# A change to a kernel

A Trainium2 kernel in raw Bass. Each change is traced through the code before it is run; then its result is given, and at the end why.

## The inputs

From the reference program:

~~~python
kernel_name = 'mk_xattn_ffn_d1_seqx_r4_30f332'
~~~

The reference program's inputs, by name, type and shape:

~~~text
x: float32 [8, 100, 256]
ctx_1024: float32 [8, 361, 256]
L0_xattn_Wq: float32 [256, 256]
L0_xattn_bq: float32 [256]
L0_xattn_Wk: float32 [256, 256]
L0_xattn_bk: float32 [256]
L0_xattn_Wv: float32 [256, 256]
L0_xattn_bv: float32 [256]
L0_xattn_Wo: float32 [256, 256]
L0_xattn_bo: float32 [256]
L0_ffn_router_w: float32 [256, 8]
L0_ffn_expert_bias: float32 [8]
L0_ffn_w1: float32 [8, 256, 256]
L0_ffn_w2: float32 [8, 256, 256]
L0_ffn_w3: float32 [8, 256, 256]
L0_ffn_sw1: float32 [256, 256]
L0_ffn_sw2: float32 [256, 256]
L0_ffn_sw3: float32 [256, 256]
~~~

## The kernel

This version passes the check below. Parts that the changes do not touch are left out, as marked.

~~~python
from contextlib import ExitStack
from typing import Any, NamedTuple
import numpy as np
import concourse.bass as bass
from concourse import mybir
F32 = mybir.dt.float32
F32R = mybir.dt.float32r
BF16 = mybir.dt.bfloat16
I32 = mybir.dt.int32
U32 = mybir.dt.uint32
ACT = mybir.ActivationFunctionType
ALU = mybir.AluOpType
AX_X = mybir.AxisListType.X
P = 128
BANK = 512
EPS = 1e-5
PARTS = 3
RUNS = [(0, 3, 0), (1, 3, 48), (2, 1, 99)]
# ... lines 19 to 28 left out
def at(n):
    return Step(n // 2, n % 2)
# ... lines 31 to 34 left out
def wait_count(eng, sem, count):
    if isinstance(count, int) and count <= 0:
        return
    eng.wait_ge(sem, count)
def xattn_ffn(nc, x, ctx_in, wq, bq, wk, bk, wv, bv, wo, bo, router_w, expert_bias,
              w1, w2, w3, sw1, sw2, sw3, out):
    B, SQ, D = x.shape
    SK = ctx_in.shape[1]
    H = 16
    HD = D // H
    E, _, F = w1.shape
    KC = D // P
    FC = F // P
    TC = (SK + P - 1) // P
# ... lines 49 to 51 left out
    HG = 4
    G = H // HG
    GQ = HG * SQ
    COPIES = sum(k for _, k, _ in RUNS)
    ROWS = COPIES * HD + PARTS
    ONES = 96
    NT = B * SQ
    HALF = NT // 2
    HB = B // 2
    HM = H // KC
    SCALE = HD ** -0.5
    S_BANKS = TC
    TOPK = 2
# ... lines 65 to 67 left out
    UP = KC * 2 * F
# ... lines 69 to 72 left out
    with ExitStack() as ctx:
        def place(offset, name, shape, dt=F32):
            return nc.alloc_sbuf_tensor_at(name, shape, dt, offset=offset)
# ... lines 76 to 85 left out
        def sem(name):
            return ctx.enter_context(nc.semaphore(name))
# ... lines 88 to 95 left out
        xnT = place(early, "xnT", [P, KC, NT])
        qf = place(early + 4 * KC * NT, "qf", [P, KC, NT])
        qr = place(early + 8 * KC * NT, "qr", [P, KC, NT])
        qp = place(early + 12 * KC * NT, "qp", [P, PARTS, KC, NT], BF16)
        early += 12 * KC * NT + 2 * PARTS * KC * NT
        wkv_sb = place(early, "wkv_sb", [P, 2, KC, D])
        wq_sb = place(early + 8 * KC * D, "wq_sb", [P, KC, D])
        bv_wide = place(early + 12 * KC * D, "bv_wide", [P, KC, SQ])
# ... lines 104 to 109 stand in the diff
        part_at = take(4 * (4 * KC * D + 4 * KC * SKP))
        wkv_part = [place(part_at + i * 8 * KC * D, f"wkv_part{i}", [P, 2, KC, D], F32R) for i in range(2)]
        ct_at = part_at + 16 * KC * D
        ct_part = [[place(ct_at + (2 * i + j) * 4 * KC * SKP, f"ct_part{i}_{j}", [P, KC, SKP], F32R) for j in range(2)]
# ... lines 114 to 129 left out
        kr = place(kr_at, "kr", [P, KC, SK])
        kp = place(kr_at + 2912, "kp", [P, KC, PARTS, SK], BF16)
# ... lines 132 to 142 left out
        identb = sb("identb", [P, P], BF16)
        half_neg = sb("half_neg", [P, B])
        wo_sb = sb("wo_sb", [P, KC, D])
        bq_col = sb("bq_col", [P, KC])
# ... lines 147 to 152 left out
        x_all = sb("x_all", [SQ, B, D])
# ... lines 154 to 160 left out
        mp = [sb(f"mp{i}", [SQ, PARTS, HM], BF16) for i in range(2)]
# ... lines 162 to 213 left out
        k_dram = [nc.dram_tensor(f"k_parts{i}", [KC, HM, HD, PARTS, SK], BF16, kind="Internal").ap() for i in range(3)]
        bank = [ctx.enter_context(nc.psum_tensor(f"bank{i}", [P, BANK], F32)) for i in range(8)]
        s_bank = bank[0:3]
        o_bank = bank[3]
        m_bank = bank[4:6]
        MID = range(5, 13)
# ... lines 220 to 227 stand in the diff
                   (bank[4][:, 0:SQ], bank[4][:, SQ:2 * SQ]),
                   (bank[6][:, 0:SQ], bank[6][:, SQ:2 * SQ])]
        logits_bank = [bank[6][0:E, 0:HALF], bank[5][0:E, 0:2 * SQ], bank[7][0:E, 0:2 * SQ]]
        lg_bank = [bank[5][0:SQ, 256:256 + 6 * E], bank[7][0:SQ, 256:256 + 2 * E]]
        rank_bank = [bank[3][0:SQ, 0:6 * E], bank[7][0:SQ, 320:320 + 2 * E]]
# ... lines 233 to 241 left out
        s_ident = sem("ident_ready")
        s_const = sem("consts_ready")
        s_kones = sem("k_stack_ones")
        s_noshift = sem("shift_rows_zeroed")
# ... lines 246 to 249 left out
        d_x = sem("x_in")
        d_wkv = [sem("wk_in"), sem("wv_in")]
        d_wq = sem("wq_in")
# ... lines 253 to 255 left out
        s_wkv_lo = sem("wkv_lo_ready")
        s_vec = sem("vector_chain")
        s_gp = sem("pool_chain")
# ... lines 259 to 261 left out
        s_xt_mm = sem("xn_transposed")
        s_xt = sem("xnT_ready")
        s_q_mm = sem("q_projected")
# ... lines 265 to 270 stand in the diff
        s_ct_hi = sem("ctxT_hi_ready")
        s_ct_lo = sem("ctxT_lo_ready")
        s_k_mm = sem("k_projected")
        s_k_ev = sem("k_evacuated")
        s_v_mm = sem("v_projected")
        s_v_ev = sem("v_evacuated")
        s_kp = sem("k_parts_ready")
        d_k = [sem(f"k_parts_stored_m{m}") for m in range(KC)]
        d_kst = [[sem(f"k_stack{i}_in_m{m}") for m in range(KC)] for i in range(2)]
        s_bv = sem("bv_spread")
        s_bias_mm = sem("bv_times_wo_done")
        s_bias = sem("output_bias_ready")
# ... lines 283 to 286 left out
        s_mt_ev = sem("shift_evacuated")
# ... lines 288 to 348 left out
        ROUTE = [range(B - 2), range(B - 2, B)]
# ... lines 350 to 357 left out
        def half_batches(half):
            return range(half * HB, half * HB + HB)
        def tokens(part, c, first, last):
            half = first // HALF
            return xT_part[half][part][:, c, first - half * HALF:last - half * HALF]
# ... lines 363 to 368 stand in the diff
            down = [t[:, i, 2 * UP:EW].rearrange("p (c k n) -> p c k n", c=FC, k=2) for t in (w, raw)]
            return ((w[:, i, 0:UP], w[:, i, UP:2 * UP], raw[:, i, UP:2 * UP]),
                    (down[0][:, :, 0, :], down[0][:, :, 1, :], down[1][:, :, 1, :]))
        @block.sync
        def _(sp):
            def load_ctx(b):
                wait_count(sp, s_ct_mm, KC * (b.n - 1))
                sp.dma_start(cx[b.odd][:, 0:TC - 1, :], row(ctx_in, b.n)[0:(TC - 1) * P, :].rearrange(
                    "(c p) d -> p c d", p=P)).then_inc(d_cx[b.odd], 16)
# ... lines 378 to 384 stand in the diff
                if b.n >= 2:
                    sp.wait_ge(s_s_mm, TC * (G * (b.n - 2) + G // KC * (m + 1)))
                    sp.sem_inc(s_apart, 1)
                for _, parts, first in RUNS:
                    sp.dma_start(kst[b.odd][first:first + parts * HD, m * HM:(m + 1) * HM, 0:SK],
                                 k_dram[b.n % 3][m][:, :, 0:parts, :].rearrange("h d k t -> (d k) h t")
                                 ).then_inc(d_kst[b.odd][m], 16)
            def store_q(half, m):
                cols = slice(half * HALF, (half + 1) * HALF)
                sp.wait_ge(s_qp, KC * half + m + 1)
# ... lines 395 to 405 stand in the diff
                    sp.wait_ge(s_wkv_lo, 2)
                    sp.wait_ge(s_bias, 1)
                    sp.wait_ge(d_q[1], 16 * KC)
                elif e < 5:
                    sp.wait_ge(s_s_mm, TC * G * HB)
                elif e == 5:
                    sp.wait_ge(s_ct_mm, KC * B)
                    sp.wait_ge(s_kp, KC * B)
                elif e < E:
                    sp.wait_ge(s_s_mm, TC * G * (B - E + e + 1))
# ... lines 416 to 418 left out
                first, second, third = (sw1, sw3, sw2) if e == E else (w1[e], w3[e], w2[e])
                for dst, w in ((up_raw[:, :, 0, :], first), (up_raw[:, :, 1, :], second), (down_raw[:, :, 1, :], third)):
                    sp.dma_start(dst, w.rearrange("(c p) n -> p c n", p=P)).then_inc(d_w[e], 16)
            def store_rows(batches):
                first, last = batches[0], batches[-1] + 1
# ... lines 424 to 430 stand in the diff
            sp.dma_start(wkv_sb[:, 1, :, :], wv.rearrange("(c p) n -> p c n", p=P)).then_inc(d_wkv[1], 16)
            sp.dma_start(wq_sb[:, :, :], wq.rearrange("(c p) n -> p c n", p=P)).then_inc(d_wq, 16)
            sp.dma_start(bq_col[:, :], bq.rearrange("(c p) -> p c", p=P), allow_slow_non_contiguous=True).then_inc(d_bias, 16)
            sp.dma_start(bk_col[:, :], bk.rearrange("(c p) -> p c", p=P), allow_slow_non_contiguous=True).then_inc(d_bias, 16)
            load_ctx(at(1))
# ... lines 436 to 438 left out
            sp.dma_start(rw_sb[:, :, :], router_w.rearrange("(c p) e -> p c e", p=P)).then_inc(d_late, 16)
            sp.dma_start(eb_row[:, :], expert_bias.partition_broadcast(SQ)).then_inc(d_late, 16)
# ... lines 441 to 464 stand in the diff
                if i.n + 3 < B:
                    for m in range(KC):
# ... lines 467 to 472 stand in the diff
            store_rows(LN2[0])
            store_rows(LN2[1])
# ... lines 475 to 484 left out
            for b in range(B):
                sp.wait_ge(s_acc, b + 1)
                sp.dma_start(out[b], x_all[:, b, :]).then_inc(d_out, 16)
            sp.wait_ge(d_out, 16 * B)
        @block.gpsimd
        def _(gp):
            gp.memset(ident[:, :], 0.0).then_inc(s_ones, 1)
            gp.memset(identb[:, :], 0.0).then_inc(s_ones, 1)
            gp.wait_ge(s_ones, 2)
            for t in (ident, identb):
                gp.affine_select(out=t[:, :], in_=t[:, :], compare_op=ALU.not_equal, fill=1.0, base=0,
                                 pattern=[[-1, P]], channel_multiplier=1).then_inc(s_ident, 1)
            gp.memset(half_neg[:, :], -0.5).then_inc(s_gp, 1)
            pair_of_ones = float(np.array([0x3F803F80], np.uint32).view(np.float32)[0])
            for i in range(2):
                gp.memset(kst[i][:, :, SK:SKP], 0.0).then_inc(s_kones, 1)
            gp.wait_ge(s_kones, 2)
            for i in range(2):
# ... lines 503 to 511 stand in the diff
                gp.tensor_tensor(rstd[:, cols], var_eps[:, cols], half_neg[0:SQ, cols], ALU.pow).then_inc(s_rstd, 1)
            gp.wait_ge(s_gp, 1)
            for half in range(2):
                rstd_of(half + 1, half_batches(half))
            gp.wait_ge(s_const, 4)
            for i in range(2):
                v = vaug[i][:, TC - 1, :, :].rearrange("p h d -> p (h d)")
                gp.affine_select(out=v, in_=v, compare_op=ALU.is_ge, fill=0.0, base=LAST - 1,
                                 pattern=[[0, 2 * D]], channel_multiplier=-1).then_inc(s_gp, 1)
# ... lines 521 to 525 left out
            gp.wait_ge(s_rconst, 1)
            gp.affine_select(out=earlier[:, :], in_=earlier[:, :], compare_op=ALU.is_gt, fill=0.0, base=0,
# ... lines 528 to 543 stand in the diff
                for n, (upper, lower, raw) in enumerate(weight_parts(e)):
                    wait_count(gp, s_mp, shifts + n if shifts else 0)
# ... lines 546 to 548 left out
                    ins = gp.tensor_tensor(lower, raw, upper.bitcast(F32), ALU.subtract)
                ins.then_inc(s_w, 1)
# ... lines 551 to 584 left out
                if r + XG < BLOCKS:
                    gather(r + XG)
# ... lines 587 to 595 stand in the diff
            def xn_transposed(half):
                cols = slice(half * HALF, (half + 1) * HALF)
                for c in range(KC):
                    act.wait_ge(s_xt_mm, KC * half + c + 1)
                    act.activation(xnT[:, c, cols], bank[2 * half + c][:, 0:HALF], ACT.Copy).then_inc(s_xt, 1)
            def query(half):
# ... lines 602 to 616 stand in the diff
                act.wait_ge(s_v_mm, 2 * b.n + 1)
                act.activation(vaug[b.odd][:, 0:TC - 1, :, HD:2 * HD],
                               g_bank[0][:, 0:(TC - 1) * D].rearrange("p (c h d) -> p c h d", h=H, d=HD),
                               ACT.Copy).then_inc(s_v_ev, 1)
                act.wait_ge(s_v_mm, 2 * b.n + 2)
                act.activation(vaug[b.odd][0:LAST, TC - 1, :, HD:2 * HD],
                               g_bank[1][0:LAST, 0:D].rearrange("p (h d) -> p h d", d=HD),
                               ACT.Copy).then_inc(s_v_ev, 1)
# ... lines 625 to 631 stand in the diff
                    act.wait_ge(s_s_mm, TC * (G * b.n + g) + n + 1)
                    act.activation(probs[g % 2][:, c, :], s_bank[c][:, 0:GQ], ACT.Exp, scale=SCALE).then_inc(s_exp, 1)
                    if n == 1 and evacuate_next:
                        evacuate_shift(b.plus(1), 0)
            def evacuate_sums(b):
                act.wait_ge(s_pv, G * (b.n + 1) + PV0)
                act.activation(sums[:, :], o_bank[:, 0:G * SQ], ACT.Copy).then_inc(s_sums, 1)
            def evacuate_heads(b):
                act.wait_ge(s_ht_mm, b.n + 1)
                act.activation(headsT[:, :, :], g_bank[0][:, 0:KC * SQ].rearrange("p (c q) -> p c q", c=KC),
                               ACT.Copy).then_inc(s_ht, 1)
            def weights_hi(e):
                act.wait_ge(d_w[e], 48)
                for upper, _, raw in weight_parts(e):
                    ins = act.activation(upper, raw, ACT.Copy)
                ins.then_inc(s_w_hi_act, 1)
            def xn2_hi(n):
                cols = (X2[n][0] * SQ, (X2[n][-1] + 1) * SQ)
                act.wait_ge(s_x2_mm, n + 1)
                for c in range(KC):
                    ins = act.activation(tokens(0, c, *cols), x2_bank[n][c], ACT.Copy)
                ins.then_inc(s_x2_hi, 1)
            def logits_transposed(n):
                cols = (slice(0, HALF), slice(HALF, (B - 2) * SQ), slice((B - 2) * SQ, NT))[n]
# ... lines 656 to 666 left out
            def hidden_hi(u):
# ... lines 668 to 670 left out
                act.activation(hTb[u % 2][0][:, :, 0:rows],
                               ht_bank[u % 2][:, 0:FC * P].rearrange("p (c t) -> p c t", c=FC)[:, :, 0:rows],
                               ACT.Copy).then_inc(s_hhi, 1)
            def rows_hi(r):
                act.wait_ge(s_tx, r + 1)
                wait_count(act, s_up, FRONT + r - XB + 1)
                act.activation(xTb[r % XB][0][:, :, :], xt_bank[r % 2][:, 0:KC * P].rearrange("p (c t) -> p c t", c=KC),
                               ACT.Copy).then_inc(s_xhi, 1)
            def down_lo(u):
                if units[u][0]:
# ... lines 681 to 686 stand in the diff
                act.activation(wkv_part[0][:, i, :, :], wkv_sb[:, i, :, :], ACT.Copy).then_inc(s_wkv_hi, 1)
            act.wait_ge(d_bias, 32)
# ... lines 689 to 703 stand in the diff
                if project:
                    ctx_hi(i.plus(3))
                if i.n == B - 2:
                    xn2_hi(0)
# ... lines 708 to 714 stand in the diff
                    if g == 0 and project:
                        for m in range(KC):
                            evacuate_k(i.plus(3), m)
# ... lines 718 to 730 left out
            act.activation(rw_part[0][:, :, :], rw_sb[:, :, :], ACT.Copy).then_inc(s_rw_hi, 1)
# ... lines 732 to 750 left out
            act.activation(idsT[:, :], ids_bank, ACT.Copy).then_inc(s_ids, 1)
# ... lines 752 to 763 left out
        def _(pe):
            def ctx_transposes(b):
                pe.wait_ge(d_cx[b.odd], 32 * (b.pair + 1))
                wait_count(pe, s_m_rd, H * (b.n - 2))
                for c in range(KC):
                    for t in range(TC):
                        mm = pe.transpose(m_bank[c][:, t * P:(t + 1) * P], cx[b.odd][:, t, c * P:(c + 1) * P], ident[:, :])
                    mm.then_inc(s_ct_mm, 1)
# ... lines 772 to 780 stand in the diff
                        mm = pe.matmul(g_bank[m][:, 0:SKE], wkv_part[wi][:, 0, c, m * P:(m + 1) * P],
                                       ct_part[b.odd][ci][:, c, 0:SKE], start=(n == 0), stop=(n == KC * len(PASSES) - 1))
                        n += 1
                mm.then_inc(s_k_mm, 1)
# ... lines 785 to 795 stand in the diff
                        for ci, wi in PASSES:
                            mm = pe.matmul(dst, ct_part[b.odd][ci][:, c, t * P:(t + 1) * P], wkv_part[wi][:, 1, c, :],
                                           start=(n == 0), stop=(n == KC * len(PASSES) - 1))
                            n += 1
                    if t >= TC - 2:
                        mm.then_inc(s_v_mm, 1)
            def max_scores(b, h, banks=max_banks):
                if banks[h] in banks[:h]:
                    last = max(k for k in range(h) if banks[k] == banks[h])
                    pe.wait_ge(s_m_rd, H * b.n + last + 1)
                pe.matmul(bank[banks[h]][0:SQ, 0:SK], queries(b, 0, ROWS, h), kst[b.odd][0:ROWS, h, 0:SK],
# ... lines 807 to 816 stand in the diff
                pe.wait_ge(s_exp, TC * (G * b.n + g - 1) + chunk_order(g - 1).index(c) + 1 + EXP0)
                for j in range(HG):
                    h = HG * g + j
                    mm = pe.matmul(s_bank[c][:, j * SQ:(j + 1) * SQ], kst[b.odd][0:ROWS, h, c * P:(c + 1) * P],
                                   queries(b, 0, ROWS, h), start=True, stop=True)
                mm.then_inc(s_s_mm, 1)
            def context(b, g):
                for n, c in enumerate(chunk_order(g)):
                    pe.wait_ge(s_exp, TC * (G * b.n + g) + n + 1 + EXP0)
# ... lines 826 to 842 left out
            def attn_out(b):
                pe.wait_ge(s_ht, b.n + 1)
                for c in range(KC):
                    mm = pe.matmul(g_bank[0][0:SQ, 0:D], headsT[:, c, :], wo_sb[:, c, :], start=(c == 0), stop=(c == KC - 1))
# ... lines 847 to 853 stand in the diff
                    for j, b in enumerate(half_batches(half)):
# ... lines 855 to 902 stand in the diff
                    pe.wait_ge(s_m_rd, H * (B - 1))
                if n == 1:
                    pe.wait_ge(s_m_rd, H * B)
# ... lines 906 to 913 left out
            def logits_of(n):
                cols = ((0, HALF), (HALF, (B - 2) * SQ), ((B - 2) * SQ, NT))[n]
# ... lines 916 to 928 left out
            def iteration(i, project=True, maxima=True, before=True, ahead=2):
# ... lines 930 to 936 left out
                for g in range(G):
                    if g % (G // KC) == 0:
                        pe.wait_ge(s_mt_ev, KC * i.n + g // (G // KC) + 1)
                    def maximum(j):
                        h = HG * g + j
# ... lines 942 to 949 stand in the diff
                            else:
                                pe.wait_ge(s_v_ev, 2 * (i.n + 2))
                        if maxima:
                            max_scores(i.plus(1), h)
                    if g == 0:
                        for n in range(TC):
                            if n == TC - 1:
                                pe.wait_ge(s_mt_ev, KC * (i.n + 1))
                            scores(i, g, n)
                        if project:
                            pe.wait_ge(s_ct_lo, KC * (i.n + 4))
# ... lines 961 to 1043 left out
            def ids(n):
                pe.wait_ge(s_onehot, n + 1)
                first, last = ROUTE[n][0] * TOPK, (ROUTE[n][-1] + 1) * TOPK
# ... lines 1047 to 1064 left out
            def up(u, expert=None):
# ... lines 1066 to 1074 left out
                for c in range(KC):
                    for wi, xi in PASSES:
                        xs = xTb[i % XB][xi][:, c, :] if routed else tokens(xi, c, i * SQ, (i + 1) * SQ)
                        first = wi * UP + c * 2 * F
# ... lines 1079 to 1090 left out
            def down(u, expert=None):
# ... lines 1092 to 1097 left out
                for c in range(FC):
                    first = 2 * UP + c * 2 * D
                    pe.matmul(dst[0:rows, 0:2 * D], hTb[u % 2][0][:, c, 0:rows], w[:, first:first + 2 * D],
                              start=(c == 0), stop=False)
                for c in range(FC):
                    first = 2 * UP + c * 2 * D
# ... lines 1104 to 1145 left out
        def _(ve):
            chain = [0]
            def link(ins):
                chain[0] += 1
                ins.then_inc(s_vec, 1)
                ve.wait_ge(s_vec, chain[0])
            ve.sem_inc(s_o_ev, O0)
            for i in range(2):
                ve.memset(cx[i][:, TC - 1, :], 0.0).then_inc(s_const, 1)
            for i in range(2):
                ve.memset(vaug[i][:, :, :, :], 1.0).then_inc(s_const, 1)
            ve.memset(earlier[:, :], 1.0).then_inc(s_rconst, 1)
            ve.memset(ones[:, :], 1.0)
# ... lines 1159 to 1164 stand in the diff
            def var_and_eps(batches):
                first, last = batches[0], batches[-1]
                for b in batches:
                    ins = row_stats(b)
                link(ins)
                for b in batches:
                    ins = ve.bn_aggr(mv[:, b, :], stats[:, b, :])
                link(ins)
                ve.tensor_scalar(var_eps[:, first:last + 1], mv[:, first:last + 1, 1], EPS, None, ALU.add).then_inc(s_var, 1)
            def normalise_x(ready, round_, batches):
                ve.wait_ge(s_rstd, round_)
                for b in batches:
                    ve.tensor_scalar(xn[:, b, :], x_all[:, b, :], mv[:, b, 0:1], rstd[:, b:b + 1],
                                     ALU.subtract, ALU.mult).then_inc(ready, 1)
            def cut_query(half):
                cols = slice(half * HALF, (half + 1) * HALF)
                for m in range(KC):
                    ve.wait_ge(s_qf, KC * half + m + 1)
                    link(ve.tensor_tensor(qr[:, m, cols], qf[:, m, cols], qp[:, 0, m, cols], ALU.subtract))
                    link(ve.tensor_copy(qp[:, 1, m, cols], qr[:, m, cols]))
                    ve.tensor_tensor(qp[:, 2, m, cols], qr[:, m, cols], qp[:, 1, m, cols], ALU.subtract).then_inc(s_qp, 1)
            def ctx_lo(b):
                for c in range(KC):
                    ve.wait_ge(s_ct_hi, KC * b.n + c + 1)
                    ve.tensor_tensor(ct_part[b.odd][1][:, c, :], m_bank[c][:, 0:SKP],
                                     ct_part[b.odd][0][:, c, :].bitcast(F32), ALU.subtract).then_inc(s_ct_lo, 1)
# ... lines 1191 to 1221 left out
            def normalise(b):
# ... lines 1223 to 1226 left out
                ve.tensor_tensor(heads_q[:, :, :], both[:, :, HD:2 * HD],
                                 rden[:, :].unsqueeze(2).to_broadcast([SQ, H, HD]), ALU.mult).then_inc(s_norm, 1)
            def add_attn_out(b):
                ve.wait_ge(s_o_mm, b.n + 1)
                row = x_all[:, bass.ds(b.n, 1), :].rearrange("q a d -> q (a d)")
                ve.tensor_tensor(row, g_bank[0][0:SQ, 0:D], row, ALU.add).then_inc(s_o_ev, 1)
            def weights_lo(i):
# ... lines 1234 to 1240 stand in the diff
            weights_lo(0)
# ... lines 1242 to 1258 stand in the diff
                    ctx_lo(i.plus(3))
                if maxima:
                    maxima_and_shifts(i.plus(1), before)
                elif before:
                    normalise(i.plus(-1))
            def xn2_lo(n):
                cols = (X2[n][0] * SQ, (X2[n][-1] + 1) * SQ)
                ve.wait_ge(s_x2_hi, n + 1)
                for c in range(KC):
                    ins = ve.tensor_tensor(tokens(1, c, *cols), x2_bank[n][c], tokens(0, c, *cols).bitcast(F32),
                                           ALU.subtract)
                ins.then_inc(s_x2_lo, 1)
            def router_constants():
                ve.wait_ge(d_late, 16 * LATE)
                ve.wait_ge(s_rw_hi, 1)
                ve.tensor_tensor(rw_part[1][:, :, :], rw_sb[:, :, :], rw_part[0][:, :, :].bitcast(F32),
                                 ALU.subtract).then_inc(s_rw_lo, 1)
# ... lines 1276 to 1282 left out
                link(ve.tensor_scalar(run_i[:, :], part_i[:, :], VB - 1, None, ALU.bitwise_and))
                link(ve.tensor_copy(run_of[:, :], run_i[:, :]))
                ve.tensor_scalar(same_v[:, :], count_f[:, 0:VB], run_of[:, 0:1], float(-FAR), ALU.is_equal, ALU.mult)
                link(ve.tensor_scalar(before_v[:, :], count_f[:, 0:VB], run_of[:, 0:1], None, ALU.is_lt))
                ve.tensor_tensor(before_v[:, :], before_v[:, :], same_v[:, :], ALU.add)
# ... lines 1288 to 1293 stand in the diff
            var_and_eps(LN2[0])
            iteration(at(3))
            normalise_x(s_xn2, 3, LN2[0])
            iteration(at(4))
            ve.wait_ge(s_o_ev, HB + O0)
# ... lines 1299 to 1325 left out
            def top_of(n):
                for b in ROUTE[n]:
                    ins = ve.max(top8[:, b, :], biased[:, b, :])
                link(ins)
                for b in ROUTE[n]:
                    ins = ve.max_index(top8_i[:, b, :], top8[:, b, :], biased[:, b, :])
                link(ins)
            def choose(n):
                for b in ROUTE[n]:
                    ins = ve.tensor_tensor(is12[:, b, :, :], count_f[0:SQ, 0:E].unsqueeze(1).to_broadcast([SQ, TOPK, E]),
# ... lines 1336 to 1339 left out
            def slots_of(n):
                many = len(ROUTE[n])
                ve.wait_ge(s_rank_mm, n + 1)
                for k in range(TOPK):
                    ins = ve.tensor_tensor(picked[:, span(n), k, :], rank_bank[n].rearrange("q (b e) -> q b e", e=E),
# ... lines 1345 to 1352 left out
            def onehots(n):
                first, last = ROUTE[n][0] * TOPK, (ROUTE[n][-1] + 1) * TOPK
# ... lines 1355 to 1364 left out
                for k in range(2):
                    ins = ve.tensor_tensor(block_onehot[:, first:last, k, :], block_hit[:, 0:many, :],
# ... lines 1367 to 1369 left out
            def gates_of(n):
                for k in range(TOPK):
                    ins = ve.tensor_tensor(picked[:, span(n), k, :], is12[:, span(n), k, :], score[:, span(n), :], ALU.mult)
# ... lines 1373 to 1415 left out
            def weights_lo_of(e):
                ve.wait_ge(s_w_hi_act, e - 5)
                for upper, lower, raw in weight_parts(e):
                    ins = ve.tensor_tensor(lower, raw, upper.bitcast(F32), ALU.subtract)
# ... lines 1420 to 1499 left out
~~~

## The check

Each version is built for the chip and then run in the instruction-level simulator with its race detector on. The run must end, and the outputs must be finite and agree with the reference within bounds. A version can fail by a data race, a semaphore race, a deadlock, NaN or inf, wrong values, a read of memory that it has not written, or a refusal by the build. The simulator fills memory that was never written with NaN and refuses most reads of bytes that still belong to an earlier tile. The race detector takes semaphore waits and drains, with what follows from them, as order. Queue order serves between TensorE's matmuls and transposes, except in the row-tile case below; on another engine it does not order a compute instruction's write after an earlier compute instruction's read, whatever the distance. It also counts as data races, when nothing orders them, two engines on one PSUM bank and 32-partition quadrant, reads included; two matmuls from different row tiles of one tiling mode into one bank and quadrant; and two Pool instructions in which different Q7 cores both read or both write the same 16 partitions, the cores being counted from each operand's start partition. A wait on an engine's compute instruction covers its earlier compute instructions. Most reads of SBUF or PSUM bytes last written under another tensor's name are refused, padding included.

## Change 1, to the kernel above

~~~diff
--- before.py
+++ after.py
@@ -104,6 +104,8 @@
         bo_rows = place(early + 12 * KC * D + 4 * KC * SQ, "bo_rows", [SQ, D])
         middle = wb_at + 3 * ONE
         qst = [place(middle, "qst0", [ROWS, H, HALF], BF16)]
+        select = place(middle + 2 * H * HALF, "select", [P, PARTS, HM, ROWS + 1], BF16)
+        kp_ahead = place(middle + 2 * H * HALF + 2 * PARTS * HM * (ROWS + 1), "kp_ahead", [P, KC, PARTS, SK], BF16)
         cx = [place(middle + 2 * ONE + i * 4 * TC * D, f"cx{i}", [P, TC, D]) for i in range(2)]
         kf = place(middle + 2 * ONE + 8 * TC * D, "kf", [P, KC, SK])
         kst = [place(wb_at + (6 + i) * ONE, f"kst{i}", [ROWS, H, SKP], BF16) for i in range(2)]
@@ -220,8 +222,9 @@
         max_banks = [4 + h % 2 for h in range(MID.start)]
         max_banks += [(5, 7, 4)[(h - MID.start) % 3] for h in MID]
         max_banks += [4 + (h - MID.stop) % 2 for h in range(MID.stop, H)]
-        first_max_banks = [(4, 5, 1, 2)[h % 4] for h in range(H)]
-        mt_bank = [b[ONES:ONES + PARTS, 0:HM * SQ // 2].bitcast(BF16) for b in (bank[7], bank[0])]
+        first_max_banks = [4 + h % 2 for h in range(H)]
+        sel_banks = (0, 1, 2, 0)
+        first_mt_bank, *mt_bank = [b[ONES:ONES + PARTS, 0:HM * SQ // 2].bitcast(BF16) for b in (bank[3], bank[7], bank[0])]
         g_bank = bank[6:8]
         x2_bank = [(bank[4][:, 0:HALF], bank[5][:, 0:HALF]),
                    (bank[4][:, 0:2 * SQ], bank[4][:, 2 * SQ:4 * SQ]),
@@ -265,6 +268,10 @@
         s_qf = sem("qf_ready")
         s_qp = sem("q_parts_ready")
         d_q = [sem(f"q_parts_stored{i}") for i in range(2)]
+        s_noshift_first = sem("first_shift_rows_zeroed")
+        s_select = sem("select_ready")
+        s_sel_mm = sem("first_stack_selected")
+        s_sel_ev = sem("first_stack_evacuated")
         d_qst = [sem(f"q_stack_in{i}") for i in range(2)]
         d_cx = [sem(f"ctx_in{i}") for i in range(2)]
         s_ct_mm = sem("ctx_transposed")
@@ -363,6 +370,12 @@
         def queries(b, first, last, heads):
             cols = slice(b.n % HB * SQ, (b.n % HB + 1) * SQ)
             return qst[b.n // HB][first:last, heads, cols]
+        def kp_of(b):
+            return kp_ahead if b.n == 1 else kp
+        def kp_free(b):
+            return 16 * (b.n - (b.n in (1, 2)))
+        def shift_bank(b, m):
+            return first_mt_bank if b.n == 0 and m == 0 else mt_bank[m]
         def weight_parts(e):
             w, raw = (ws, ws_raw) if e == E else (wb, wb_raw)
             i = 0 if e == E else e
@@ -378,7 +391,7 @@
                 sp.dma_start(cx[b.odd][0:LAST, TC - 1, :], row(ctx_in, b.n)[(TC - 1) * P:SK, :]).then_inc(d_cx[b.odd], 16)
             def store_k(b, m):
                 sp.wait_ge(s_kp, KC * b.n + m + 1)
-                sp.dma_start(k_dram[b.n % 3][m].rearrange("h d k t -> (h d) k t"), kp[:, m, :, :]).then_inc(d_k[m], 16)
+                sp.dma_start(k_dram[b.n % 3][m].rearrange("h d k t -> (h d) k t"), kp_of(b)[:, m, :, :]).then_inc(d_k[m], 16)
             def stack_k(b, m):
                 sp.wait_ge(d_k[m], 16 * (b.n + 1))
                 sp.sem_inc(s_apart, 1)
@@ -395,11 +408,12 @@
                 sp.dma_start(q_dram[:, m * P:(m + 1) * P, cols].rearrange("q p t -> p q t"),
                              qp[:, :, m, cols]).then_inc(d_q[half], 16)
             def stack_q_parts(half):
-                cols = slice(half * HALF, (half + 1) * HALF)
+                built = 0 if half else SQ
+                cols = slice(half * HALF + built, (half + 1) * HALF)
                 sp.wait_ge(d_q[half], 16 * KC)
                 for part, copies, first in RUNS:
                     for k in range(copies):
-                        sp.dma_start(qst[half][first + k:first + copies * HD:copies, :, :],
+                        sp.dma_start(qst[half][first + k:first + copies * HD:copies, :, built:HALF],
                                      q_dram[part, :, cols].rearrange("(h d) t -> d h t", d=HD)).then_inc(d_qst[half], 16)
             def load_weights(e):
                 if e < 3:
@@ -424,7 +438,8 @@
                 sp.wait_ge(s_xn2, last)
                 sp.dma_start(xn_dram[first * SQ:last * SQ, :].rearrange("(b q) d -> q b d", q=SQ),
                              xn[:, first:last, :]).then_inc(d_xn, 16)
-            sp.dma_start(x_all[:, :, :], x.rearrange("b q d -> q b d")).then_inc(d_x, 16)
+            for first, last in ((0, 96), (96, SQ)):
+                sp.dma_start(x_all[first:last, :, :], x[:, first:last, :].rearrange("b q d -> q b d")).then_inc(d_x, 16)
             sp.wait_ge(s_const, 2)
             load_ctx(at(0))
             sp.dma_start(wkv_sb[:, 0, :, :], wk.rearrange("(c p) n -> p c n", p=P)).then_inc(d_wkv[0], 16)
@@ -441,24 +456,20 @@
             load_ctx(at(2))
             sp.wait_ge(s_kones, 6)
             store_k(at(0), 0)
+            store_k(at(0), 1)
+            stack_k(at(0), 0)
             store_q(0, 0)
-            store_k(at(0), 1)
+            store_k(at(1), 0)
             store_q(0, 1)
-            stack_k(at(0), 0)
+            stack_k(at(0), 1)
+            store_k(at(1), 1)
             stack_q_parts(0)
-            stack_k(at(0), 1)
-            store_k(at(1), 0)
-            store_k(at(1), 1)
             stack_k(at(1), 0)
             stack_k(at(1), 1)
+            load_ctx(at(3))
             store_k(at(2), 0)
             store_k(at(2), 1)
-            for m in range(KC):
-                store_q(1, m)
-            load_ctx(at(3))
             def iteration(i, weights):
-                if i.n == 0:
-                    stack_q_parts(1)
                 if i.n + 4 < B:
                     load_ctx(i.plus(4))
                 stack_k(i.plus(2), 0)
@@ -467,6 +478,10 @@
                         store_k(i.plus(3), m)
                 load_weights(weights)
                 stack_k(i.plus(2), 1)
+                if i.n == 0:
+                    for m in range(KC):
+                        store_q(1, m)
+                    stack_q_parts(1)
             for n, e in enumerate((E, 0, 1, 2, 3, 4)):
                 iteration(at(n), e)
             load_weights(5)
@@ -503,9 +518,8 @@
                 gp.memset(kst[i][ONES:ROWS, :, SK - 1:SK], 1.0).then_inc(s_kones, 1)
                 gp.memset(kst[i][ONES:ROWS, :, 0:SK - 1].bitcast(F32), pair_of_ones).then_inc(s_kones, 1)
             gp.wait_ge(s_kones, 6)
-            for q in qst:
-                gp.memset(q[ONES:ONES + PARTS, :, :].bitcast(F32), 0.0).then_inc(s_noshift, 1)
-            gp.wait_ge(s_noshift, 2)
+            gp.memset(qst[1][ONES:ONES + PARTS, :, :].bitcast(F32), 0.0).then_inc(s_noshift, 1)
+            gp.wait_ge(s_noshift, 1)
             def rstd_of(round_, batches):
                 cols = slice(batches[0], batches[-1] + 1)
                 gp.wait_ge(s_var, round_)
@@ -528,16 +542,17 @@
                              pattern=[[1, SQ]], channel_multiplier=-1).then_inc(s_iota, 1)
             gp.wait_ge(s_iota, 5)
             def split_k(b):
+                parts = kp_of(b)
                 for m in range(KC):
                     n = 2 * (KC * b.n + m) + 3
                     gp.wait_ge(s_k_ev, KC * b.n + m + 1)
-                    gp.tensor_tensor(kr[:, m, :], kf[:, m, :], kp[:, m, 0, :], ALU.subtract).then_inc(s_gp, 1)
+                    gp.tensor_tensor(kr[:, m, :], kf[:, m, :], parts[:, m, 0, :], ALU.subtract).then_inc(s_gp, 1)
                     gp.wait_ge(s_gp, n + 1)
-                    wait_count(gp, d_k[m], 16 * b.n)
+                    wait_count(gp, d_k[m], kp_free(b))
                     gp.sem_inc(s_apart, 1)
-                    gp.tensor_copy(kp[:, m, 1, :], kr[:, m, :]).then_inc(s_gp, 1)
+                    gp.tensor_copy(parts[:, m, 1, :], kr[:, m, :]).then_inc(s_gp, 1)
                     gp.wait_ge(s_gp, n + 2)
-                    gp.tensor_tensor(kp[:, m, 2, :], kr[:, m, :], kp[:, m, 1, :], ALU.subtract).then_inc(s_kp, 1)
+                    gp.tensor_tensor(parts[:, m, 2, :], kr[:, m, :], parts[:, m, 1, :], ALU.subtract).then_inc(s_kp, 1)
             cuts = [0]
             def cut_weights(e, shifts=0):
                 gp.wait_ge(d_w[e], 48)
@@ -587,9 +602,9 @@
         @block.scalar
         def _(act):
             act.sem_inc(s_exp, EXP0)
-            q_bank = [bank[4:6], bank[0:2]]
+            q_bank = bank[0:2]
             def ctx_hi(b):
-                wait_count(act, s_v_mm, 2 * (b.n - 1))
+                wait_count(act, s_v_mm, 2 * (b.n - 1) if b.n > 1 else 0)
                 for c in range(KC):
                     act.wait_ge(s_ct_mm, KC * b.n + c + 1)
                     act.activation(ct_part[b.odd][0][:, c, :], m_bank[c][:, 0:SKP], ACT.Copy).then_inc(s_ct_hi, 1)
@@ -602,15 +617,15 @@
                 cols = slice(half * HALF, (half + 1) * HALF)
                 for m in range(KC):
                     act.wait_ge(s_q_mm, KC * half + m + 1)
-                    act.activation(qf[:, m, cols], q_bank[half][m][:, 0:HALF], ACT.Identity, bias=bq_col[:, m:m + 1])
-                    act.activation(qp[:, 0, m, cols], q_bank[half][m][:, 0:HALF], ACT.Identity,
+                    act.activation(qf[:, m, cols], q_bank[m][:, 0:HALF], ACT.Identity, bias=bq_col[:, m:m + 1])
+                    act.activation(qp[:, 0, m, cols], q_bank[m][:, 0:HALF], ACT.Identity,
                                    bias=bq_col[:, m:m + 1]).then_inc(s_qf, 1)
             def evacuate_k(b, m):
                 wait_count(act, s_kp, KC * (b.n - 1) + m + 1)
-                wait_count(act, d_k[m], 16 * b.n)
+                wait_count(act, d_k[m], kp_free(b))
                 act.wait_ge(s_k_mm, KC * b.n + m + 1)
                 act.activation(kf[:, m, :], g_bank[m][:, 0:SK], ACT.Identity, bias=bk_col[:, m:m + 1])
-                act.activation(kp[:, m, 0, :], g_bank[m][:, 0:SK], ACT.Identity,
+                act.activation(kp_of(b)[:, m, 0, :], g_bank[m][:, 0:SK], ACT.Identity,
                                bias=bk_col[:, m:m + 1]).then_inc(s_k_ev, 1)
             def evacuate_v(b):
                 wait_count(act, s_pv, G * (b.n - 1) + PV0)
@@ -625,7 +640,7 @@
             def evacuate_shift(b, m):
                 act.wait_ge(s_mt_mm, KC * b.n + m + 1)
                 act.activation(queries(b, ONES, ONES + PARTS, slice(m * HM, (m + 1) * HM)),
-                               mt_bank[m].rearrange("s (h q) -> s h q", h=HM), ACT.Copy).then_inc(s_mt_ev, 1)
+                               shift_bank(b, m).rearrange("s (h q) -> s h q", h=HM), ACT.Copy).then_inc(s_mt_ev, 1)
             def exponentials(b, g, evacuate_next=False):
                 act.wait_ge(s_pv, G * b.n + g - 1 + PV0)
                 for n, c in enumerate(chunk_order(g)):
@@ -681,6 +696,11 @@
                     act.wait_ge(s_dn, u + 1)
                     wait_count(act, s_y, u - 1)
                     act.activation(yc[u % 2][:, :], y_bank[u % 2][:, D:2 * D], ACT.Copy).then_inc(s_yc, 1)
+            def first_stack(n):
+                act.wait_ge(s_sel_mm, n + 1)
+                act.activation(qst[0][0:ROWS, n * HG:(n + 1) * HG, 0:SQ],
+                               bank[sel_banks[n]][0:ROWS, 0:GQ].rearrange("s (h q) -> s h q", h=HG),
+                               ACT.Copy).then_inc(s_sel_ev, 1)
             ctx_hi(at(0))
             for i in range(2):
                 act.wait_ge(d_wkv[i], 16)
@@ -689,15 +709,19 @@
             evacuate_k(at(0), 0)
             xn_transposed(0)
             evacuate_k(at(0), 1)
+            ctx_hi(at(1))
             query(0)
+            for m in range(KC):
+                evacuate_k(at(1), m)
+            act.wait_ge(s_noshift_first, 1)
+            for n in range(G):
+                first_stack(n)
+            ctx_hi(at(2))
             act.wait_ge(s_gp, 3)
             evacuate_v(at(0))
-            ctx_hi(at(1))
-            for m in range(KC):
-                evacuate_k(at(1), m)
             xn_transposed(1)
             query(1)
-            ctx_hi(at(2))
+            evacuate_v(at(1))
             for m in range(KC):
                 evacuate_k(at(2), m)
             def iteration(i, project=True, maxima=True, before=True):
@@ -708,7 +732,7 @@
                 evacuate_shift(i, 1)
                 if before:
                     evacuate_sums(i.plus(-1))
-                if maxima:
+                if maxima and before:
                     evacuate_v(i.plus(1))
                 for g in range(G):
                     exponentials(i, g, evacuate_next=maxima and g == G - 1)
@@ -772,9 +796,10 @@
             def project_k(b, m):
                 if m == 0:
                     pe.wait_ge(s_ct_lo, KC * (b.n + 1))
-                wait_count(pe, s_v_ev, 1 + m if b.n == 1 else 2 * b.n - 3 + m)
-                if b.n == 2:
-                    pe.wait_ge(s_k_ev, KC + m + 1)
+                if b.n in (1, 3):
+                    pe.wait_ge(s_k_ev, KC * (b.n - 1) + m + 1)
+                elif b.n:
+                    pe.wait_ge(s_v_ev, 3 + m if b.n == 2 else 2 * b.n - 3 + m)
                 n = 0
                 for c in range(KC):
                     for wi, ci in PASSES:
@@ -785,11 +810,16 @@
             def project_v(b, chunks=range(TC), ahead=2):
                 for t in chunks:
                     if t == 0:
-                        pe.wait_ge(s_k_ev, KC * min(b.n + 2, B) if b.n else KC)
-                        if not (isinstance(b.pair, int) and b.n < 2):
+                        if b.n == 1:
+                            pe.wait_ge(s_v_ev, 1)
+                        else:
+                            pe.wait_ge(s_k_ev, KC * min(b.n + 2, B))
+                        if b.n > 1:
                             pe.wait_ge(s_o_ev, b.n - ahead + O0)
-                    if t == TC - 1 and b.n > 0:
-                        pe.wait_ge(s_mt_ev, KC * (b.n + 1 - ahead) + 1 if b.n > 1 else 1)
+                    if t == TC - 1 and b.n == 1:
+                        pe.wait_ge(s_v_ev, 2)
+                    if t == TC - 1 and b.n > 1:
+                        pe.wait_ge(s_mt_ev, KC * (b.n + 1 - ahead) + 1)
                     dst = g_bank[0][:, t * D:(t + 1) * D] if t < TC - 1 else g_bank[1][:, 0:D]
                     n = 0
                     for c in range(KC):
@@ -807,10 +837,10 @@
                           start=True, stop=True).then_inc(s_m_mm, 1)
             def shift_transpose(b, m):
                 pe.wait_ge(s_mp, KC * b.n + m + 1)
-                if m == 0:
+                if m == 0 and b.n:
                     pe.wait_ge(s_m_rd, H * b.n + MID.stop)
                 for h in range(HM):
-                    mm = pe.transpose(mt_bank[m][:, h * SQ:(h + 1) * SQ], mp[m][:, :, h], identb[0:SQ, 0:SQ])
+                    mm = pe.transpose(shift_bank(b, m)[:, h * SQ:(h + 1) * SQ], mp[m][:, :, h], identb[0:SQ, 0:SQ])
                 mm.then_inc(s_mt_mm, 1)
             def scores(b, g, n):
                 c = chunk_order(g)[n]
@@ -847,7 +877,7 @@
                 mm.then_inc(s_o_mm, 1)
             pe.sem_inc(s_pv, PV0)
             pe.wait_ge(s_ident, 2)
-            q_bank = [bank[4:6], bank[0:2]]
+            q_bank = bank[0:2]
             def xn_transposes(half):
                 pe.wait_ge(s_xn, HB * (half + 1))
                 for c in range(KC):
@@ -855,48 +885,66 @@
                         mm = pe.transpose(bank[2 * half + c][:, j * SQ:(j + 1) * SQ], xn[:, b, c * P:(c + 1) * P],
                                           ident[0:SQ, 0:SQ])
                     mm.then_inc(s_xt_mm, 1)
-            def query(half):
-                pe.wait_ge(d_wq, 16)
-                pe.wait_ge(s_xt, KC * (half + 1))
-                for m in range(KC):
-                    for c in range(KC):
-                        mm = pe.matmul(q_bank[half][m][:, 0:HALF], wq_sb[:, c, m * P:(m + 1) * P],
-                                       xnT[:, c, half * HALF:(half + 1) * HALF], start=(c == 0), stop=(c == KC - 1))
-                    mm.then_inc(s_q_mm, 1)
+            def query(half, m):
+                if m == 0:
+                    pe.wait_ge(d_wq, 16)
+                    pe.wait_ge(s_xt, KC * (half + 1))
+                for c in range(KC):
+                    mm = pe.matmul(q_bank[m][:, 0:HALF], wq_sb[:, c, m * P:(m + 1) * P],
+                                   xnT[:, c, half * HALF:(half + 1) * HALF], start=(c == 0), stop=(c == KC - 1))
+                mm.then_inc(s_q_mm, 1)
+            def select_heads(n):
+                m = n // 2
+                pe.wait_ge(s_qp, m + 1)
+                if sel_banks[n] in sel_banks[:n]:
+                    pe.wait_ge(s_sel_ev, sel_banks.index(sel_banks[n]) + 1)
+                for j in range(HG):
+                    for part in range(PARTS):
+                        mm = pe.matmul(bank[sel_banks[n]][0:ROWS, j * SQ:(j + 1) * SQ], select[:, part, n * HG % HM + j, 0:ROWS],
+                                       qp[:, part, m, 0:SQ], start=(part == 0), stop=(part == PARTS - 1))
+                mm.then_inc(s_sel_mm, 1)
             ctx_transposes(at(0))
             pe.wait_ge(s_wkv_lo, 1)
             project_k(at(0), 0)
             xn_transposes(0)
             project_k(at(0), 1)
-            query(0)
-            pe.wait_ge(s_wkv_lo, 2)
-            project_v(at(0))
-            pe.wait_ge(s_qf, KC)
             ctx_transposes(at(1))
+            for m in range(KC):
+                query(0, m)
+            for m in range(KC):
+                project_k(at(1), m)
             pe.wait_ge(s_bv, 1)
             for c in range(KC):
                 mm = pe.matmul(o_bank[0:SQ, 0:D], bv_wide[:, c, :], wo_sb[:, c, :], start=(c == 0), stop=(c == KC - 1))
             mm.then_inc(s_bias_mm, 1)
-            for m in range(KC):
-                project_k(at(1), m)
-            pe.wait_ge(s_bias, 1)
-            xn_transposes(1)
-            query(1)
+            pe.wait_ge(s_select, 1)
+            pe.wait_ge(s_qf, KC)
+            for n in range(G):
+                select_heads(n)
             ctx_transposes(at(2))
-            for m in range(KC):
-                project_k(at(2), m)
-            project_v(at(1), [0])
+            pe.wait_ge(s_ct_lo, 3 * KC)
+            pe.wait_ge(s_wkv_lo, 2)
+            pe.wait_ge(s_noshift_first, 1)
+            pe.wait_ge(s_noshift, 1)
+            pe.wait_ge(s_sel_ev, G)
+            for h in range(H):
+                if h % HM == 0:
+                    pe.wait_ge(d_kst[0][h // HM], 16 * len(RUNS))
+                max_scores(at(0), h, first_max_banks)
+                if h in (1, 2, 3):
+                    project_v(at(0), [h - 1])
+                if h == 4:
+                    pe.wait_ge(s_bias, 1)
+                    xn_transposes(1)
+                if h in (6, 7):
+                    query(1, h - 6)
+                if h in (8, 9, 10):
+                    project_v(at(1), [h - 8])
+                if h in (12, 13):
+                    project_k(at(2), h - 12)
+                if h == H - 2:
+                    shift_transpose(at(0), 0)
             pe.wait_ge(s_qf, 2 * KC)
-            pe.wait_ge(s_noshift, 2)
-            pe.wait_ge(d_qst[0], 16 * COPIES)
-            for m in range(KC):
-                pe.wait_ge(d_kst[0][m], 16 * len(RUNS))
-                for h in range(m * HM, (m + 1) * HM):
-                    max_scores(at(0), h, first_max_banks)
-                    if h == HM:
-                        project_v(at(1), [1])
-            shift_transpose(at(0), 0)
-            project_v(at(1), [2])
             def xn2_transposes(n):
                 pe.wait_ge(s_xn2, X2[n][-1] + 1)
                 if n == 0:
@@ -942,8 +990,8 @@
                         if maxima and h % HM == 0:
                             m = h // HM
                             pe.wait_ge(d_kst[i.plus(1).odd][m], 16 * len(RUNS) * (i.plus(1).pair + 1))
-                            if i.n + 1 == HB:
-                                pe.wait_ge(d_qst[1], 16 * COPIES)
+                            if i.n + 1 in (1, HB):
+                                pe.wait_ge(d_qst[(i.n + 1) // HB], 16 * COPIES)
                         if maxima and max_banks[h] not in max_banks[:h] and max_banks[h] == 7:
                             if project:
                                 pe.wait_ge(s_k_ev, KC * (i.n + 4))
@@ -1159,6 +1207,7 @@
             for i in range(2):
                 ve.memset(id_scale[i * VB:(i + 1) * VB, :], (float(FAR), 1.0)[i])
             ve.memset(expert_of[VB:P, :], 0.0)
+            ve.memset(qst[0][ONES:ONES + PARTS, :, :].bitcast(F32), 0.0).then_inc(s_noshift_first, 1)
             def row_stats(b):
                 r = x_all[:, bass.ds(b, 1), :].rearrange("q a d -> q (a d)")
                 return ve.bn_stats(stats[:, bass.ds(b, 1), :].rearrange("q a s -> q (a s)"), r)
@@ -1234,7 +1283,15 @@
                 ve.wait_ge(s_wkv_hi, i + 1)
                 ve.tensor_tensor(wkv_part[1][:, i, :, :], wkv_sb[:, i, :, :], wkv_part[0][:, i, :, :].bitcast(F32),
                                  ALU.subtract).then_inc(s_wkv_lo, 1)
-            ve.wait_ge(d_x, 16)
+            def selection():
+                ve.wait_ge(s_ident, 2)
+                link(ve.memset(select[:, :, :, :].rearrange("p k h r -> p (k h r)").bitcast(F32), 0.0))
+                for part, copies, first in RUNS:
+                    ins = ve.tensor_copy(
+                        select[:, part, :, first:first + copies * HD].rearrange("p h (d k) -> p h d k", k=copies),
+                        identb[:, :].rearrange("p (h d) -> p h d", d=HD).unsqueeze(3).to_broadcast([P, HM, HD, copies]))
+                ins.then_inc(s_select, 1)
+            ve.wait_ge(d_x, 32)
             for half in range(2):
                 var_and_eps(half_batches(half))
             ctx_lo(at(0))
@@ -1242,17 +1299,17 @@
             for half in range(2):
                 normalise_x(s_xn, half + 1, half_batches(half))
             weights_lo(1)
+            selection()
+            ctx_lo(at(1))
             ve.wait_ge(d_late, 16 * LATE)
             ve.tensor_copy(bv_wide[:, :, :], bv_col[:, :].unsqueeze(2).to_broadcast([P, KC, SQ])).then_inc(s_bv, 1)
             cut_query(0)
-            ctx_lo(at(1))
             ve.wait_ge(s_bias_mm, 1)
             ve.tensor_tensor(out_bias[:, :], o_bank[0:SQ, 0:D], bo_rows[:, :], ALU.add).then_inc(s_bias, 1)
+            ctx_lo(at(2))
             ve.wait_ge(s_bias, 1)
             link(ve.tensor_tensor(x_all[:, :, :], x_all[:, :, :],
                                   out_bias[:, :].unsqueeze(1).to_broadcast([SQ, B, D]), ALU.add))
-            cut_query(1)
-            ctx_lo(at(2))
             maxima_and_shifts(at(0), banks=first_max_banks)
             def iteration(i, project=True, maxima=True, before=True):
                 if project:
@@ -1288,6 +1345,7 @@
                 ve.tensor_copy(id_part[:, :, :, :], id_bits[:, :, :, :])
                 link(ve.tensor_scalar(expert_of[0:VB, :], expert_i[0:VB, :], 1.0 / FAR, None, ALU.mult))
             iteration(at(0), before=False)
+            cut_query(1)
             iteration(at(1))
             iteration(at(2))
             ve.wait_ge(s_o_ev, 2 + O0)
~~~

### Trace

1. The hunks, in order.
- Placement: `select` and `kp_ahead` are added behind `qst0` in `middle`.
- Banks: `first_max_banks` becomes banks 4/5, `sel_banks` is (0,1,2,0), and `first_mt_bank` is bank 3.
- New semaphores: `s_noshift_first`, `s_select`, `s_sel_mm`, `s_sel_ev`.
- Helpers: `kp_of`, `kp_free`, `shift_bank`.
- Sync: `store_k` source; `stack_q_parts` skips the first SQ columns of half 0; `x` loads in two DMAs; stores and stacks are reordered; half 1 of q moves to the end of iteration 0.
- Pool: only `qst[1]` is zeroed; `split_k` uses `kp_of`.
- Scalar: `q_bank` is banks 0 and 1; `ctx_hi` count is rewritten; `first_stack` is new; the prologue is reordered; `evacuate_v(at(1))` moves to the prologue.
- Tensor: `project_k`/`project_v` waits, `shift_transpose`, `query(half, m)`, `select_heads`, a prologue interleaved over `h`, and the `d_qst` wait.
- Vector: memset of `qst[0]` rows 96..98, `selection`, `d_x` 32, `ctx_lo(at(2))` before the maxima, and `cut_query(1)` after iteration 0.

2. Constants. RUNS start at 0, 48, 99 with 3, 3, 1 copies, so HD = 16, D = 256, KC = 2, HM = 8, COPIES = 7, ROWS = 115. `s_bank` is three banks, so TC = 3.

3. Is the selected stack laid out as the DMA would lay it out? `select[:, part, h, first + d*copies + k]` holds `identb[:, 16h+d]`. The DMA writes rows `first+k` with step `copies`, so row first + k + d*copies. They agree. n = 0 takes m 0 heads 0..3; n = 3 takes m 1 heads 12..15. Rows 96..98 get zero columns from the memset, whose free size 3*8*116 is even for the F32 view. The three parts accumulate with start on part 0, and each j group ends before the next begins, so cleared written-bits cost nothing. Each write at j uses its own SQ columns.

4. Writers of `qst[0]`: VectorE zeroes rows 96..98 first, ACT waits `s_noshift_first`, and the DMA writes only columns SQ onward on the other rows. Batch 1 reads those after `d_qst[0]` at `i.n + 1 in (1, HB)`, index 1//HB = 0. This is closed by that wait.

5. Can `kp_free` = 16 at b = 2 be met by a mixture of stores 0 and 1, the shared-semaphore hazard the Trainium skill's DMA page warns of? `stack_k(at(0), m)` waits `d_k[m]` at 16 before `store_k(at(1), m)` is issued, for m = 0 and for m = 1. There is no mixture. For b = 1 the buffer is `kp_ahead`, untouched before; b = 3 waits 48.

6. Banks 6/7 in the prologue. k(0) goes in free; k(1) waits `s_k_ev` 1+m; v(0) waits `s_k_ev` 4; v(1) waits `s_v_ev` 1 then 2; k(2) waits 3+m; k(3) waits `s_k_ev` 5+m. Each names the last reader. Bank 3 goes bias, xn transposes (after `s_bias`), then the shift transpose after `s_xt` 4 in `query(1, 0)`. Banks 0 and 1 for `query(1)` follow `s_sel_ev` 4.

7. Reordered contexts. ACT's prologue is now `ctx_hi(at(0))`, k(0), xn, `ctx_hi(at(1))`, `query(0)`, k(1), four `first_stack`, `ctx_hi(at(2))`, `s_gp` 3, `evacuate_v(at(0))`. The count is `wait_count(act, s_v_mm, 2 * (b.n - 1) if b.n > 1 else 0)`. For b = 0 and 1 it is 0 and returns at once. For b = 2 it is 2, a positive int, so `wait_ge(s_v_mm, 2)` is issued. It protects `ct_part[0]`, still to be read by v(0).

8. Who raises `s_v_mm` to 2? Only `project_v` does, `if t >= TC - 2`, so at t = 1 and t = 2. For batch 0 these calls now stand only inside the `for h in range(H)` loop, `if h in (1, 2, 3): project_v(at(0), [h - 1])`, so t = 1 at h = 2 and t = 2 at h = 3. The value reaches 2 at h = 3. The old block had `project_v(at(0))` right after `query(0)`; that is removed.

9. Does the TensorE stream reach h = 3 without `ctx_hi(at(2))`? Before the loop it runs `ctx_transposes(at(2))`, then `pe.wait_ge(s_ct_lo, 3 * KC)`, which is 6. Each `ctx_lo` adds KC = 2, so batches 0 and 1 give 4. The other 2 need `ctx_lo(at(2))` on VectorE, whose first line there is `ve.wait_ge(s_ct_hi, KC * b.n + c + 1)`, value 5. `s_ct_hi` stands at 4 until ACT's `ctx_hi(at(2))` runs, and that sits behind `s_v_mm` 2.

10. Cycle: PE waits `s_ct_lo` 6, VectorE waits `s_ct_hi` 5, ACT waits `s_v_mm` 2, and PE would supply that only at h = 3, behind its own wait. Could a hidden initial increment of `s_v_mm` open it, as for `s_exp` and `s_pv`? `evacuate_v` waits `2 * b.n + 1` and `2 * b.n + 2` with no offset, so `s_v_mm` counts from zero. The shape constants do not matter: 3*KC always needs the third context.

11. Is anything earlier fatal? ACT before that point needs `s_k_mm`, `s_q_mm` and `s_sel_mm`, all issued by PE before its wait. `select_heads` needs `s_qp`, from `cut_query(0)`, which comes before the blocked `ctx_lo`. `s_bias` likewise comes before it. So the streams arrive exactly at the cycle. Space: `select` adds 5568 bytes and `kp_ahead` 12*SK bytes; with ONE unprinted, the exact fit in the two slots cannot be formed.

12. Forecast: the three-engine wait cycle holds on every schedule and stops the run in the prologue, before any output. The placements, bank reuse and DMA counts examined close on their printed waits, so the expected first failure is a deadlock.

Verdict before the run: it deadlocks (chance of passing: 3 in 100).

### Result

The version deadlocked.

~~~text
DeadlockException: Deadlock detected!
simulate(): machine quiescent with 9 timeline(s) still parked — deadlock:
  Core 0: ACT waits for PE, PE waits for DVE, DVE waits for ACT.
  Core 0: ACT is stuck at I-906 (EventSemaphore, just before kernel.py:610): v_projected (Sem142) is 0 and must be >= 2. PE I-1798 (Matmult, kernel.py:827) would add 1, but comes 17 instructions after I-1779, where PE is stuck; 15 more instructions would add to it.
  Core 0: PE is stuck at I-1779 (EventSemaphore, just before kernel.py:836): ctxT_lo_ready (Sem139) is 4 and must be >= 6. DVE I-5262 (TensorTensor, kernel.py:1238) would add 1, but DVE is stuck at it; 11 more instructions would add to it.
  Core 0: DVE is stuck at I-5262 (TensorTensor, kernel.py:1238): ctxT_hi_ready (Sem138) is 4 and must be >= 5. ACT I-907 (Activation, kernel.py:610) would add 1, but comes 1 instruction after I-906, where ACT is stuck; 11 more instructions would add to it.
  Core 0: SP is stuck at I-258 (DMACopy, kernel.py:394): k_parts_ready (Sem144) is 4 and must be >= 5. PL I-542 (TensorTensor, kernel.py:555) would add 1, but comes 3 instructions after I-536, where PL is stuck; 11 more instructions would add to it.
  Core 0: PL is stuck at I-536 (TensorTensor, kernel.py:549): k_evacuated (Sem141) is 4 and must be >= 5. ACT I-934 (Activation, kernel.py:628) would add 1, but c
~~~

## Trying a fix

Step 10 found it: ACT at `v_projected` 0 of 2, PE at `ctxT_lo_ready` 4 of 6, DVE at `ctxT_hi_ready` 4 of 5. The repair must issue `project_v(at(0))` before PE's wait, since both ACT's `ct_part[0]` guard and PE's bank 4/5 guard are needed.

~~~diff
--- before.py
+++ after.py
@@ -923,6 +923,7 @@
                 select_heads(n)
             ctx_transposes(at(2))
+            pe.wait_ge(s_wkv_lo, 2)
+            project_v(at(0))
             pe.wait_ge(s_ct_lo, 3 * KC)
-            pe.wait_ge(s_wkv_lo, 2)
             pe.wait_ge(s_noshift_first, 1)
             pe.wait_ge(s_noshift, 1)
@@ -932,6 +933,4 @@
                     pe.wait_ge(d_kst[0][h // HM], 16 * len(RUNS))
                 max_scores(at(0), h, first_max_banks)
-                if h in (1, 2, 3):
-                    project_v(at(0), [h - 1])
                 if h == 4:
                     pe.wait_ge(s_bias, 1)
~~~

`project_v(at(0))` now needs only `s_k_ev` 4 and `s_wkv_lo` 2, both supplied before ACT's blocked wait, so `s_v_mm` reaches 2 and the third context passes. Banks 6 and 7 are free after k(1), and v(1) still waits for `s_v_ev`. The risk is a second fault hidden behind the deadlock: the left-out order of `maxima_and_shifts` against the transpose at `H - 2`, or an overlap of `select` or `kp_ahead`. A pass is more likely than not. Chance of passing: 77 in 100.

The patched version passed the check.

The run confirms that the ring is gone and that no fault behind it fails the check; the patched version was not run on a chip. The patch cures the fault: it keeps both guards and moves `project_v(at(0))` ahead of the `s_ct_lo` wait. It gives up the interleaving of batch 0's V projection with the maxima at h = 1 to 3. The other interleaved calls stay. No run tested the moved `s_wkv_lo` wait alone.

## Why change 1 failed

A count cannot be met by increments that stand behind a wait which itself needs that count; this follows from the in-order instruction streams and the printed waits. In the first passing kernel, `project_v(at(0))` stood before `ctx_transposes(at(2))`, so the count was reached. The Trainium skill's page on debugging hangs names unsatisfiable semaphore waits as a cause of hangs, so a chip would hang too (not run).

The trace in hindsight. The forecast was right, and steps 7 to 10 decided it. The message also settles step 10's doubt about a hidden initial increment, since `v_projected` is 0, and bears out step 11's claim that the streams reach this point.

Step 11's list of what ACT needs is incomplete: `evacuate_k` also waits on `s_kp` from Pool, for example, but that is met. It left the space question open, because `ONE` is not printed. The patched version does not touch the new placements, and it builds and passes with them. Step 4's list of the writers of `qst[0]` leaves out `evacuate_shift`, which writes rows 96 to 98 later; the deadlock does not turn on it.

To carry over. When work is moved later in an engine's stream, list the waits on its completion count on other engines, and check that no wait before its new place needs, directly or through another engine, work queued behind those waits.
